# A change to a kernel

A Trainium2 kernel in raw Bass. Each change is traced through the code before it is run; then its result is given, and at the end why.

## The reference

~~~python
import numpy as np
import jax
import jax.numpy as jnp
def _softmax(x, axis=-1):
    return jax.nn.softmax(x, axis=axis)
def _gelu(x):
    return jax.nn.gelu(x, approximate=True)
def _silu(x):
    return jax.nn.silu(x)
def _sigmoid(x):
    return jax.nn.sigmoid(x)
def _layernorm(x, axis=-1, eps=1e-05):
    m = jnp.mean(x, axis=axis, keepdims=True)
    v = jnp.var(x, axis=axis, keepdims=True)
    return (x - m) / jnp.sqrt(v + eps)
def _scatter_add(tgt, idx, src, axis=0):
    return tgt.at[idx].add(src)
def _segment_sum(src, seg, n):
    return jax.ops.segment_sum(src, seg, n)
kernel_name = 'mk_seq_postln_d1_jaxref_r4_f37549'
def setup_inputs(seed: int=0):
    np.random.seed(seed)
    _w = jnp.asarray
    def _L0_attn_setup():
        import jax, jax.numpy as jnp
        import numpy as np
        B, T, H, DK, DV = (4, 512, 256, 256, 256)
        key = jax.random.key(seed)
        ks = jax.random.split(key, 9)
        s = lambda fan_in: 1.0 / np.sqrt(fan_in)
        return {'y_all': jax.random.normal(ks[0], (B, T, H), dtype=jnp.float32), 'Wq': jax.random.uniform(ks[1], (H, DK), jnp.float32, -s(H), s(H)), 'bq': jax.random.uniform(ks[2], (DK,), jnp.float32, -s(H), s(H)), 'Wk': jax.random.uniform(ks[3], (H, DK), jnp.float32, -s(H), s(H)), 'bk': jax.random.uniform(ks[4], (DK,), jnp.float32, -s(H), s(H)), 'Wv': jax.random.uniform(ks[5], (H, DV), jnp.float32, -s(H), s(H)), 'bv': jax.random.uniform(ks[6], (DV,), jnp.float32, -s(H), s(H)), 'Wo': jax.random.uniform(ks[7], (DV, H), jnp.float32, -s(DV), s(DV)), 'bo': jax.random.uniform(ks[8], (H,), jnp.float32, -s(DV), s(DV))}
    _L0_attn_in = _L0_attn_setup()
    def _L0_ffn_setup():
        import jax, jax.numpy as jnp
        import numpy as np
        BLOCK = 16
        _GRID = jnp.array([0.0, 0.5, 1.0, 1.5, 2.0, 3.0, 4.0, 6.0], dtype=jnp.float32)
        _MID = jnp.array([0.25, 0.75, 1.25, 1.75, 2.5, 3.5, 5.0], dtype=jnp.float32)
        def fp4_quant_dequant(x):
            shape = x.shape
            xb = x.reshape(shape[:-1] + (shape[-1] // BLOCK, BLOCK))
            scale = jnp.max(jnp.abs(xb), axis=-1, keepdims=True) / 6.0
            scale = jnp.maximum(scale, jnp.float32(1e-12))
            xn = xb / scale
            idx = jnp.searchsorted(_MID, jnp.abs(xn))
            q = _GRID[idx] * jnp.sign(xn) * scale
            return q.reshape(shape)
        def fp4_linear(x, w):
            xq = fp4_quant_dequant(x)
            wq = fp4_quant_dequant(w)
            return jnp.einsum('bsk,nk->bsn', xq, wq)
        key = jax.random.key(seed)
        k1, k2, k3, k4 = jax.random.split(key, 4)
        H, I = (256, 704)
        x = jax.random.normal(k1, (4, 1024, H), dtype=jnp.float32)
        w_gate = jax.random.normal(k2, (I, H), dtype=jnp.float32) * 0.02
        w_up = jax.random.normal(k3, (I, H), dtype=jnp.float32) * 0.02
        w_down = jax.random.normal(k4, (H, I), dtype=jnp.float32) * 0.02
        return {'x': x, 'w_gate': w_gate, 'w_up': w_up, 'w_down': w_down}
    _L0_ffn_in = _L0_ffn_setup()
    _d = {'L0_attn_y_all': _L0_attn_in['y_all'], 'L0_attn_Wq': _L0_attn_in['Wq'], 'L0_attn_bq': _L0_attn_in['bq'], 'L0_attn_Wk': _L0_attn_in['Wk'], 'L0_attn_bk': _L0_attn_in['bk'], 'L0_attn_Wv': _L0_attn_in['Wv'], 'L0_attn_bv': _L0_attn_in['bv'], 'L0_attn_Wo': _L0_attn_in['Wo'], 'L0_attn_bo': _L0_attn_in['bo'], 'L0_ffn_w_gate': _L0_ffn_in['w_gate'], 'L0_ffn_w_up': _L0_ffn_in['w_up'], 'L0_ffn_w_down': _L0_ffn_in['w_down']}
    _x0 = _d['L0_attn_y_all']
    _d['L0_attn_y_all'] = jax.random.normal(jax.random.fold_in(jax.random.key(seed), 1), (8, 2048, 256), dtype=_x0.dtype)
    del _x0
    return _d
def reference(L0_attn_y_all, L0_attn_Wq, L0_attn_bq, L0_attn_Wk, L0_attn_bk, L0_attn_Wv, L0_attn_bv, L0_attn_Wo, L0_attn_bo, L0_ffn_w_gate, L0_ffn_w_up, L0_ffn_w_down):
    def _L0_attn_ref(y_all, Wq, bq, Wk, bk, Wv, bv, Wo, bo):
        import jax, jax.numpy as jnp
        import numpy as np
        B, T, H, DK, DV = (4, 512, 256, 256, 256)
        dk = Wq.shape[1]
        q = (y_all @ Wq + bq) / jnp.sqrt(jnp.asarray(dk, y_all.dtype))
        k = y_all @ Wk + bk
        v = y_all @ Wv + bv
        scores = jnp.einsum('bqd,bkd->bqk', q, k)
        t = y_all.shape[1]
        causal = jnp.tril(jnp.ones((t, t), dtype=bool))
        scores = jnp.where(causal[None], scores, jnp.asarray(-jnp.inf, scores.dtype))
        w = jax.nn.softmax(scores, axis=-1)
        ctx = jnp.einsum('bqk,bkd->bqd', w, v)
        return ctx @ Wo + bo
    def _L0_ffn_ref(x, w_gate, w_up, w_down):
        import jax, jax.numpy as jnp
        import numpy as np
        BLOCK = 16
        _GRID = jnp.array([0.0, 0.5, 1.0, 1.5, 2.0, 3.0, 4.0, 6.0], dtype=jnp.float32)
        _MID = jnp.array([0.25, 0.75, 1.25, 1.75, 2.5, 3.5, 5.0], dtype=jnp.float32)
        def fp4_quant_dequant(x):
            shape = x.shape
            xb = x.reshape(shape[:-1] + (shape[-1] // BLOCK, BLOCK))
            scale = jnp.max(jnp.abs(xb), axis=-1, keepdims=True) / 6.0
            scale = jnp.maximum(scale, jnp.float32(1e-12))
            xn = xb / scale
            idx = jnp.searchsorted(_MID, jnp.abs(xn))
            q = _GRID[idx] * jnp.sign(xn) * scale
            return q.reshape(shape)
        def fp4_linear(x, w):
            xq = fp4_quant_dequant(x)
            wq = fp4_quant_dequant(w)
            return jnp.einsum('bsk,nk->bsn', xq, wq)
        gate = fp4_linear(x, w_gate)
        y = fp4_linear(x, w_up)
        h = jax.nn.silu(gate) * y
        return fp4_linear(h, w_down)
    x = L0_attn_y_all
    x = _layernorm(x + _L0_attn_ref(x, L0_attn_Wq, L0_attn_bq, L0_attn_Wk, L0_attn_bk, L0_attn_Wv, L0_attn_bv, L0_attn_Wo, L0_attn_bo), axis=-1)
    x = _layernorm(x + _L0_ffn_ref(x, L0_ffn_w_gate, L0_ffn_w_up, L0_ffn_w_down), axis=-1)
    return x
_drawn_inputs = setup_inputs
def setup_inputs(seed=0):
    import zlib
    import numpy as np
    out = dict(_drawn_inputs(seed))
    spreads = {}
    factors = {'L0_attn_Wq': 5.852,
     'L0_attn_bq': 8.0,
     'L0_attn_Wk': 5.786,
     'L0_attn_bk': 64.0,
     'L0_attn_bv': 2.707}
    for name, (base, spread) in spreads.items():
        noise = np.random.default_rng([zlib.crc32(name.encode()), seed]).standard_normal(out[name].shape)
        drawn = base * np.exp(spread * noise) if base else spread * noise
        out[name] = jnp.asarray(drawn.astype(out[name].dtype))
    for name, factor in factors.items():
        out[name] = (out[name] * factor).astype(out[name].dtype)
    return out
~~~

## The kernel

This version passes the check below. Parts that the changes do not touch are left out, as marked.

~~~python
import concourse.bass as bass
from concourse import mybir
from contextlib import ExitStack
F32 = mybir.dt.float32
F32R = mybir.dt.float32r
BF16 = mybir.dt.bfloat16
U32 = mybir.dt.uint32
ALU = mybir.AluOpType
ACT = mybir.ActivationFunctionType
AX = mybir.AxisListType
P = 128
BATCH, SEQ, H, INNER = 8, 2048, 256, 704
KH = H // P
TILES = SEQ // P
CHUNK = 4
ROWS = CHUNK * P
CHUNKS = TILES // CHUNK
BLOCK = 16
HALF = INNER // 2
# ... lines 20 to 25 stand in the diff
NUDGE = 1.0 + 2.0 ** -22
MAGIC = 1.5 * 2.0 ** 22
# ... lines 28 to 30 left out
FFN_TILES = 2 * INNER // P
def groups(i):
    return i // CHUNK + 1
# ... lines 34 to 40 stand in the diff
SETUP_BANKS = 4
GROUPS_BEFORE = [sum(groups(j) for j in range(i)) for i in range(TILES + 1)]
def program(nc, y, Wq, bq, Wk, bk, Wv, bv, Wo, bo, wg, wu, wd, out):
    ctx = ExitStack()
    with ctx:
        def sb(name, shape, dt=F32):
            return ctx.enter_context(nc.sbuf_tensor(name, shape, dt))
# ... lines 48 to 81 stand in the diff
        neg_max = sb("neg_max", [P, 1])
        exp_bias = sb("exp_bias", [P, 2])
# ... lines 84 to 89 left out
        hamax, hinv = (sb(n, [P, INNER // BLOCK]) for n in ("hamax", "hinv"))
        xscale, hscale = sb("xscale", [P, 2, H // BLOCK]), sb("hscale", [P, 2, INNER // BLOCK])
        psS = ctx.enter_context(nc.psum_tensor("psS", [P, CHUNKS * ROWS], F32))
        psA = ctx.enter_context(nc.psum_tensor("psA", [P, ROWS], F32))
        psB = ctx.enter_context(nc.psum_tensor("psB", [P, ROWS], F32))
        psC = ctx.enter_context(nc.psum_tensor("psC", [P, ROWS], F32))
        psO = ctx.enter_context(nc.psum_tensor("psO", [P, ROWS], F32))
        w_loaded = sem("w_loaded")
        ffn_loaded = sem("ffn_loaded")
        consts_set = sem("consts_set")
        prep = sem("prep")
        prep_pe = sem("prep_pe")
# ... lines 102 to 109 left out
        v_done = sem("v_done")
        turned_y = sem("turned_y")
        turned_x = sem("turned_x")
# ... lines 113 to 116 left out
        exp_done = sem("exp_done")
        pT_hi_set = sem("pT_hi_set")
        proj_hi_set = sem("proj_hi_set")
        v_hi_set = sem("v_hi_set")
        yT_hi_set = sem("yT_hi_set")
        xT_hi_set = sem("xT_hi_set")
        hT_hi_set = sem("hT_hi_set")
        silu_done = sem("silu_done")
# ... lines 125 to 127 left out
        pT_lo_set = sem("pT_lo_set")
        proj_lo_set = sem("proj_lo_set")
        v_lo_set = sem("v_lo_set")
        yT_lo_set = sem("yT_lo_set")
        xT_lo_set = sem("xT_lo_set")
# ... lines 133 to 139 left out
        h_scale = sem("h_scale")
        h_abs = sem("h_abs")
        h_magic = sem("h_magic")
        ln2 = sem("ln2")
# ... lines 144 to 150 stand in the diff
        x_quant = sem("x_quant")
        h_quant = sem("h_quant")
# ... lines 153 to 157 left out
        raw_qT, raw_kT, raw_vT = raw_q, raw_k, raw_v
        raw_bvb = raw[:, 2048:2048 + KH * P]
        raw_bkb = raw[:, 2304:2304 + KH * P]
        raw_bo = raw[0:1, 2560:2560 + H]
        raw_ones = raw[0:1, 2816:2816 + P]
        raw_bv, raw_bk, raw_bq = raw[:, 2944:2944 + KH], raw[:, 2946:2946 + KH], raw[:, 2948:2948 + KH]
        FW = FFN_TILES * H
# ... lines 165 to 171 stand in the diff
        w_banks = []
        for k in range(KH):
            for c in range(-(-FFN_TILES // CHUNK)):
                lo, hi = c * CHUNK, min((c + 1) * CHUNK, FFN_TILES)
# ... lines 176 to 185 left out
        value_bank, x_bank = score_bank(2), score_bank(3)
# ... lines 187 to 194 left out
        def blocks(ap, n=BLOCK):
            return ap.rearrange("p (b k) -> p b k", k=n)
# ... lines 197 to 200 left out
        def after_tile(it, t, each=1, more=0):
            return it * (TILES * each) + (t * each + more)
        def after_group(it, t, g):
            on, i = turns(t)
            return it * GROUPS_BEFORE[TILES] + (on * GROUPS_BEFORE[TILES] + GROUPS_BEFORE[i] + g)
        def after_piece(it, c, more):
            return it * (KH * CHUNKS) + (KH * c + more)
        def wait(eng, semaphore, value):
            if not (isinstance(value, int) and value <= 0):
                eng.wait_ge(semaphore, value)
# ... lines 211 to 214 left out
        def exists(tile, end):
            return tile >= 0 and (end is None or tile < end)
        def chunk_work(t, end=None):
# ... lines 218 to 234 stand in the diff
            return it * (16 * CHUNKS // 2) + 16 * (t // CHUNK // 2 + 1)
        def piece_dst(piece, q):
            c, m = piece
# ... lines 238 to 243 left out
        def _(sp):
# ... lines 245 to 277 left out
            for n in range(2):
                sp.wait_ge(y_loaded[n], 16 * (BATCH * CHUNKS // 2))
        @block.gpsimd
        def _(pool):
            pool.memset(ident[:, :], 0.0).then_inc(consts_set, 1)
# ... lines 283 to 302 stand in the diff
            pool.tensor_tensor(up, up, up_magic, ALU.add).then_inc(up_quant, 1)
            pool.wait_ge(up_quant, 2)
# ... lines 305 to 317 stand in the diff
                pool.tensor_tensor(yb[:, t % 2, :], y_in[:, t % (2 * CHUNK), :], vbias[:, :], ALU.add).then_inc(yb_set, 1)
            def quant_div(done, it, t, out, src, inv, n, scale, each, at):
                wait(pool, scale, after_tile(it, t, each, at))
                pool.tensor_tensor(blocks(out), blocks(src), spread(inv, n), ALU.mult).then_inc(done, 1)
# ... lines 322 to 330 left out
            def step(it, t, end=None):
                def has(lag):
                    return exists(t - lag, end)
                if has(4):
                    quant_div(h_quant, it, t - 4, hv, h, hinv[:, :], INNER // BLOCK, h_scale, 4, 4)
                if has(2):
                    quant_div(x_quant, it, t - 2, xv[:, :], nx1[:, (t - 2) % 6, :], xinv[:, :], H // BLOCK,
# ... lines 338 to 345 stand in the diff
                    wait(pool, h_quant, after_tile(it, t - 4, 4, 2))
                    pool.tensor_tensor(hp.bitcast(F32), hv, hp.bitcast(F32), ALU.subtract).then_inc(h_quant, 1)
                    h_times_scale(it, t - 4)
                if has(2):
                    wait(pool, x_magic, after_tile(it, t - 2, more=1))
# ... lines 351 to 365 left out
        def _(act):
            def copy_work(it, kind, which):
                if kind == "pair":
                    wait(act, turned_y, work_counted(it, kind, which))
                    act.activation(yT_hi[:, :, pair_cols(which)], psC[:, :].rearrange("p (k n) -> p k n", k=KH),
                                   ACT.Copy).then_inc(yT_hi_set, 1)
                else:
# ... lines 373 to 386 stand in the diff
            def step(it, t, end=None):
                def has(lag):
                    return exists(t - lag, end)
                on, i = turns(t)
# ... lines 391 to 402 left out
                def silu(a):
                    wait(act, gate_done, after_tile(it, t - 3, 2, a + 1))
                    wait(act, h_done, after_tile(it, t - 4, 2, a + 1))
                    act.activation(gate[:, a * HALF:(a + 1) * HALF], gate_bank(a)[:, 0:HALF],
                                   ACT.Silu).then_inc(silu_done, 1)
# ... lines 408 to 420 stand in the diff
                    act.activation(probs[:, t % 2, 0:(i + 1) * P], psS[:, 0:(i + 1) * P], ACT.Exp,
# ... lines 422 to 439 stand in the diff
                    act.activation(c2[:, t % 2, :], nz2[:, :], ACT.Identity, scale=-1.0, bias=mv2[:, 0:1]).then_inc(c2_set, 1)
                if has(7):
                    wait(act, rstd_set, t - 1)
                    wait(act, c2_set, after_tile(it, t - 7, more=1))
# ... lines 444 to 456 stand in the diff
                                   bias=mv1[:, 0:1]).then_inc(nx1_set, 1)
                if has(3):
# ... lines 459 to 465 left out
        def _(dve):
            count = [0]
            def link(ins):
                count[0] += 1
                ins.then_inc(prep, 1)
                dve.wait_ge(prep, count[0])
            def split(hi, lo, src):
                link(dve.tensor_copy(hi, src))
                link(dve.tensor_tensor(lo, src, hi.bitcast(F32), ALU.subtract))
            def w_scales(w, n, sixth=SIXTH):
                link(dve.tensor_reduce(wamax[:, n, :], blocks(w), AX.X, ALU.max, apply_absolute_value=True))
                link(dve.tensor_scalar(wscale[:, n, :], wamax[:, n, :], sixth, 6e-12 * sixth, ALU.mult, ALU.max))
# ... lines 478 to 501 stand in the diff
            link(dve.tensor_copy(raw_kT, psS[:, ROWS:ROWS + KH * H]))
            link(dve.tensor_copy(raw_vT, psS[:, 2 * ROWS:2 * ROWS + KH * H]))
# ... lines 504 to 509 left out
            w_magics(first, 0)
            assert count[0] == PREP_FIRST_M
# ... lines 512 to 523 stand in the diff
                    wait(dve, yT_hi_set, work_counted(it, kind, which))
                    dve.tensor_tensor(yT_lo[:, :, pair_cols(which)], psC[:, :].rearrange("p (k n) -> p k n", k=KH),
                                      yT_hi[:, :, pair_cols(which)].bitcast(F32), ALU.subtract).then_inc(yT_lo_set, 1)
                else:
                    wait(dve, proj_hi_set, work_counted(it, kind, which))
                    dve.scalar_tensor_tensor(out=piece_dst(which, qT_lo), in0=psC[:, :],
                                             scalar=qbias[:, which[1]:which[1] + 1],
                                             in1=piece_dst(which, qT_hi).bitcast(F32), op0=ALU.add,
                                             op1=ALU.subtract).then_inc(proj_lo_set, 1)
# ... lines 533 to 553 left out
            def step(it, t, end=None):
                def has(lag):
                    return exists(t - lag, end)
# ... lines 557 to 585 left out
                if has(4):
                    gated(t - 4, 1)
                    h_max(t - 4, 1)
                    wait(dve, h_scale, after_tile(it, t - 4, 4, 2))
# ... lines 590 to 603 stand in the diff
                    if has(4):
                        magics(h_magic, h_abs, t - 4, hp)
                if has(0):
                    for c in range(groups(i)):
                        wait(dve, scores_done, after_group(it, t, c + 1))
                        lo, hi = c * ROWS, min((c + 1) * ROWS, (i + 1) * P)
# ... lines 610 to 615 left out
                if has(6):
                    wait(dve, ln2, after_tile(it, t - 6, 3, 1))
                    dve.bn_stats(st2[:, :], nz2[:, :]).then_inc(ln2, 1)
                if has(0):
                    wait(dve, max_merged, after_tile(it, t, more=1))
                    wait(dve, row_shift_set, after_tile(it, t, more=1))
                    shift = row_shift[:, t % 2:t % 2 + 1]
# ... lines 623 to 654 stand in the diff
                    dve.reciprocal(row_inv[:, :], row_sum[:, (t - 1) % 2:(t - 1) % 2 + 1]).then_inc(ln1, 1)
                    wait(dve, pv_group, after_group(it, t, 0))
                    wait(dve, yb_set, after_tile(it, t - 1, more=1))
                    wait(dve, nx1_set, after_tile(it, t - 2, more=1))
# ... lines 659 to 671 left out
                if has(1) or has(6):
                    if has(1):
                        wait(dve, ln1, after_tile(it, t - 1, 4, 4))
                    if has(6):
# ... lines 676 to 683 stand in the diff
                    wait(dve, nx1_set, after_tile(it, t - 1, more=1))
                    block_max(x_scale, nx1[:, (t - 1) % 6, :], xamax[:, :])
# ... lines 686 to 702 left out
        def _(pe):
            def three(dst, a_hi, a_lo, b_hi, b_lo, first, last):
                pe.matmul(dst, a_hi, b_hi, start=first, stop=False)
# ... lines 706 to 712 stand in the diff
                        mm = pe.transpose(psS[:, n * ROWS + m * H + k * P:n * ROWS + m * H + (k + 1) * P],
                                          raw_w[:, k * H + m * P:k * H + (m + 1) * P], ident[:, :])
            mm.then_inc(prep_pe, 1)
            pe.wait_ge(prep, PREP_TURNED)
            def product(dst, a, b, extra=None):
                for k in range(KH):
                    mm = pe.matmul(dst, a(k), b(k), start=(k == 0), stop=(k == KH - 1 and extra is None))
                if extra is not None:
                    mm = pe.matmul(dst, *extra, start=False, stop=True)
                return mm
            def rows_of(w, k):
                return w[:, k * H:(k + 1) * H]
            def block_of(w, k, m):
                return w[:, k * H + m * P:k * H + (m + 1) * P]
            def spread_of(b, k):
                return b[:, k * P:(k + 1) * P]
            for m in range(KH):
                product(psS[:, m * H:(m + 1) * H], lambda k: block_of(raw_qT, k, m), lambda k: rows_of(raw_kT, k))
                product(psS[:, ROWS + m * H:ROWS + (m + 1) * H], lambda k: block_of(raw_vT, k, m),
                        lambda k: rows_of(raw_o, k))
                product(psS[:, 3 * ROWS + m:3 * ROWS + m + 1], lambda k: block_of(raw_kT, k, m),
                        lambda k: raw_bq[:, k:k + 1])
            product(psS[:, 3 * ROWS + KH:3 * ROWS + KH + 1], lambda k: spread_of(raw_bkb, k),
# ... lines 736 to 743 stand in the diff
                    for k in range(KH):
                        for j in range(2):
                            mm = pe.transpose(psC[:, (2 * k + j) * P:(2 * k + j + 1) * P],
                                              y_in[:, which % 4 * 2 + j, k * P:(k + 1) * P], ident[:, :])
                    mm.then_inc(turned_y, 1)
# ... lines 749 to 755 stand in the diff
                    mm.then_inc(proj_done, 1)
            pe.wait_ge(prep, PREP_ATTN)
            for n, work in enumerate(first_work):
# ... lines 759 to 784 left out
            def step(it, t, end=None):
                def has(lag):
                    return exists(t - lag, end)
                on, i = turns(t)
                tp = t - 1
                n = groups(turns(tp)[1]) if has(1) else 0
                ip = turns(tp)[1]
                def scores():
                    wait(pe, proj_lo_set, after_piece(it, t // CHUNK, KH))
# ... lines 794 to 808 stand in the diff
                def turn_p(g, freed):
                    if g < n:
                        if g == 0:
                            wait(pe, exp_done, after_tile(it, tp, more=1))
                        wait(pe, *freed)
                        for j in range(g * CHUNK, min((g + 1) * CHUNK, ip + 1)):
                            mm = pe.transpose(psAB(g)[:, (j % CHUNK) * P:(j % CHUNK + 1) * P],
                                              probs[:, tp % 2, j * P:(j + 1) * P], ident[:, :])
                        mm.then_inc(turned_p, 1)
                def with_v(g):
                    if 0 <= g < n:
                        wait(pe, pT_lo_set, after_group(it, tp, g + 1))
                        if g == 0:
                            wait(pe, v_lo_set, after_tile(it, tp, more=1))
                            if has(6):
                                wait(pe, ln2, after_tile(it, t - 6, 3, 1))
                            else:
                                wait(pe, ln1, after_tile(it, t - 2, 4, 2))
                        slot = (GROUPS_BEFORE[ip] + g) % 2
# ... lines 828 to 834 stand in the diff
                    for j in range(KD):
                        mm = pe.transpose(ps[:, j * P:(j + 1) * P],
                                          hq[:, (t - 5) % 2, a, j * P:(j + 1) * P], ident[:, :])
                    mm.then_inc(turned_h, 1)
                def half(dst, col):
                    for k in range(KH):
                        ks = slice(k * P, (k + 1) * P)
                        mm = three(dst[:, 0:HALF], xT_hi[:, ks], xT_lo[:, ks],
                                   wgu_hi[:, k, col:col + HALF], wgu_lo[:, k, col:col + HALF], k == 0, k == KH - 1)
                    return mm
# ... lines 845 to 905 stand in the diff
                        wait(pe, exp_done, after_tile(it, t, more=1))
                    half(gate_bank(0), 0).then_inc(gate_done, 1)
# ... lines 908 to 945 left out
~~~

## The check

Each version is built for the chip and then run in the instruction-level simulator with its race detector on. The run must end, and the outputs must be finite and agree with the reference within bounds. A version can fail by a data race, a semaphore race, a deadlock, NaN or inf, wrong values, a read of memory that it has not written, or a refusal by the build. The simulator fills memory that was never written with NaN and refuses most reads of bytes that still belong to an earlier tile.

## Change 1, to the kernel above

~~~diff
--- before.py
+++ after.py
@@ -20,6 +20,9 @@
 KD = 3
 HPAD = KD * P
 LAG = 7
+RING = CHUNKS + 1
+V_SLOTS = TILES + 1
+V_COLS = H + 2
 QSCALE = 1.0 / 16.0
 EPS = 1e-5
 SIXTH = 1.0 / 6.0
@@ -34,7 +37,7 @@
 PREP_TURNED = 8
 PREP_SCALES = PREP_TURNED + 4
 PREP_FIRST_M = PREP_SCALES + 7
-PREP_ATTN = PREP_FIRST_M + 8
+PREP_ATTN = PREP_FIRST_M + 9
 PREP_SECOND_M = PREP_ATTN + 2
 PREP_GU = PREP_SECOND_M + 3
 PREP_D = PREP_GU + 10
@@ -48,34 +51,32 @@
         def sem(name):
             return ctx.enter_context(nc.semaphore(name))
         wqk_hi, wqk_lo = sb("wqk_hi", [P, KH, H], F32R), sb("wqk_lo", [P, KH, H], F32R)
-        wvo_hi, wvo_lo = sb("wvo_hi", [P, KH, H], F32R), sb("wvo_lo", [P, KH, H], F32R)
+        wvo_hi, wvo_lo = sb("wvo_hi", [P, KH, V_COLS], F32R), sb("wvo_lo", [P, KH, V_COLS], F32R)
         wgu_hi, wgu_lo = sb("wgu_hi", [P, KH, 2 * INNER], F32R), sb("wgu_lo", [P, KH, 2 * INNER], F32R)
         wd_hi, wd_lo = sb("wd_hi", [P, 2 * KD, H], F32R), sb("wd_lo", [P, 2 * KD, H], F32R)
         qbias = sb("qbias", [P, KH])
-        shift_w = sb("shift_w", [P, H])
         shift_b = sb("shift_b", [P, 1])
         vbias = sb("vbias", [P, H])
         ident, ident_bf = sb("ident", [P, P]), sb("ident_bf", [P, P], BF16)
         mask = sb("mask", [P, P], BF16)
         minus_half = sb("minus_half", [P, 2])
         y_in = sb("y_in", [P, 2 * CHUNK, H])
-        yT_hi, yT_lo = sb("yT_hi", [P, KH, SEQ], F32R), sb("yT_lo", [P, KH, SEQ], F32R)
-        y_shift = sb("y_shift", [P, H])
+        yT_hi, yT_lo = sb("yT_hi", [P, KH, RING * ROWS], F32R), sb("yT_lo", [P, KH, RING * ROWS], F32R)
         qT_hi, qT_lo = sb("qT_hi", [P, 2, KH, ROWS], F32R), sb("qT_lo", [P, 2, KH, ROWS], F32R)
-        v_hi, v_lo = sb("v_hi", [P, TILES, H], F32R), sb("v_lo", [P, TILES, H], F32R)
+        v_hi, v_lo = sb("v_hi", [P, V_SLOTS, H], F32R), sb("v_lo", [P, V_SLOTS, H], F32R)
         pT_hi, pT_lo = sb("pT_hi", [P, 2, ROWS], F32R), sb("pT_lo", [P, 2, ROWS], F32R)
         probs = sb("probs", [P, 2, SEQ])
-        yb = sb("yb", [P, 2, H])
+        late = sb("late", [P, 6, H])
+        yb, xq, c2 = late[:, 0:2, :], late[:, 2:4, :], late[:, 4:6, :]
         z1, nx1 = sb("z1", [P, H]), sb("nx1", [P, 6, H])
         xv, xp = sb("xv", [P, H]), sb("xp", [P, H], F32R)
-        xq = sb("xq", [P, 2, H])
         xT_hi, xT_lo = sb("xT_hi", [P, H], F32R), sb("xT_lo", [P, H], F32R)
         ffn = sb("ffn", [P, 4, INNER])
         gate, h, hv = (ffn[:, n, :] for n in range(3))
         hp = ffn[:, 3, :].bitcast(F32R)
         hq = sb("hq", [P, 2, 2, HPAD])
         hT_hi, hT_lo = sb("hT_hi", [P, 2, HPAD], F32R), sb("hT_lo", [P, 2, HPAD], F32R)
-        nz2, c2, x2 = sb("nz2", [P, H]), sb("c2", [P, 2, H]), sb("x2", [P, 2, H])
+        nz2, x2 = sb("nz2", [P, H]), sb("x2", [P, 2, H])
         chunk_max = sb("chunk_max", [P, CHUNKS])
         table_probe = sb("table_probe", [P, 1])
         row_shift = sb("row_shift", [P, 2])
@@ -144,7 +145,6 @@
         c2_set = sem("c2_set")
         x2_done = sem("x2_done")
         yb_set = sem("yb_set")
-        y_shift_set = sem("y_shift_set")
         row_shift_set = sem("row_shift_set")
         var_set = sem("var_set")
         rstd_set = sem("rstd_set")
@@ -165,7 +165,8 @@
         DW = KH * INNER
         raw_gu = ffn[:, :, :].rearrange("p a n -> p (a n)")
         raw_d = nx1[:, :, :].rearrange("p a n -> p (a n)")[:, 0:DW]
-        w_magic = sb("w_magic", [P, 2, DW])
+        w_magic = (hq[:, :, :, :].rearrange("p s a n -> p (s a n)")[:, 0:DW],
+                   late[:, :, :].rearrange("p a n -> p (a n)")[:, 0:DW])
         wamax, wscale, wdiv, winv = (sb(n, [P, 2, DW // BLOCK]) for n in ("wamax", "wscale", "wdiv", "winv"))
         def setup_bank(n):
             return psS[:, (n % SETUP_BANKS) * ROWS:(n % SETUP_BANKS + 1) * ROWS]
@@ -218,17 +219,16 @@
             c, r = t // CHUNK + 1, t % CHUNK
             if not exists(c * CHUNK, end):
                 return []
-            work = [("pair", 2 * c), ("pair", 2 * c + 1), ("piece", (c, 0)), ("piece", (c, 1))]
-            if c % CHUNKS:
-                return [work[r]]
-            return work if r == CHUNK - 1 else []
+            return [[("pair", 2 * c), ("pair", 2 * c + 1), ("piece", (c, 0)), ("piece", (c, 1))][r]]
         def work_counted(it, kind, which):
             return after_pair(it, which) if kind == "pair" else after_piece(it, which[0], which[1] + 1)
         def work_split(kind):
             return yT_lo_set if kind == "pair" else proj_lo_set
         def pair_cols(pair):
-            n = pair % (TILES // 2)
-            return slice(n * 2 * P, (n + 1) * 2 * P)
+            c, n = divmod(pair, CHUNK // 2)
+            return slice(c % RING * ROWS + n * 2 * P, c % RING * ROWS + (n + 1) * 2 * P)
+        def chunk_cols(c, lo=0, hi=ROWS):
+            return slice(c % RING * ROWS + lo, c % RING * ROWS + hi)
         def after_pair(it, pair):
             return it * (TILES // 2) + pair + 1
         def y_landed(it, t):
@@ -283,20 +283,21 @@
             pool.memset(ident_bf[:, :], 0.0).then_inc(consts_set, 1)
             pool.memset(mask[:, :], 0.0).then_inc(consts_set, 1)
             pool.memset(minus_half[:, :], -0.5).then_inc(consts_set, 1)
-            pool.memset(hq[:, :, :, :], 0.0).then_inc(consts_set, 1)
             pool.memset(raw_ones, 1.0).then_inc(consts_set, 1)
             pool.memset(moments[:, :, :], 1.0).then_inc(consts_set, 1)
             for slot in range(2):
                 pool.memset(x2[:, slot, :], 0.0).then_inc(stored[slot], 16)
+            for w in (wvo_hi, wvo_lo):
+                pool.memset(w[:, :, H + 1:H + 2].bitcast(F32), 0.0).then_inc(consts_set, 1)
             pool.memset(wd_hi[:, :, :].bitcast(F32), 0.0).then_inc(consts_set, 1)
             pool.memset(wd_lo[:, :, :].bitcast(F32), 0.0).then_inc(consts_set, 1)
-            pool.wait_ge(consts_set, 9)
+            pool.wait_ge(consts_set, 10)
             for m in (ident, ident_bf):
                 pool.affine_select(out=m[:, :], in_=m[:, :], compare_op=ALU.not_equal, fill=1.0,
                                    base=0, pattern=[[-1, P]], channel_multiplier=1).then_inc(consts_set, 1)
             pool.affine_select(out=mask[:, :], in_=mask[:, :], compare_op=ALU.is_ge, fill=NEG,
                                base=0, pattern=[[-1, P]], channel_multiplier=1).then_inc(consts_set, 1)
-            up, up_magic = raw_gu[:, DW:FW], w_magic[:, 1, :]
+            up, up_magic = raw_gu[:, DW:FW], w_magic[1]
             pool.wait_ge(prep, PREP_SCALES)
             pool.tensor_tensor(blocks(up), blocks(up), spread(winv[:, 1, :], DW // BLOCK), ALU.mult).then_inc(up_quant, 1)
             pool.wait_ge(prep, PREP_SECOND_M)
@@ -305,13 +306,10 @@
             pool.tensor_tensor(up, up, up_magic, ALU.subtract).then_inc(up_quant, 1)
             pool.wait_ge(up_quant, 3)
             pool.tensor_tensor(blocks(up), blocks(up), spread(wscale[:, 1, :], DW // BLOCK), ALU.mult).then_inc(up_quant, 1)
-            def shift_product(it, t):
+            pool.wait_ge(prep, PREP_D)
+            pool.memset(hq[:, :, :, HALF:HPAD], 0.0).then_inc(consts_set, 1)
+            def residual(it, t):
                 wait(pool, y_loaded[(t // CHUNK) % 2], y_landed(it, t))
-                wait(pool, row_shift_set, after_tile(it, t))
-                pool.tensor_tensor(y_shift[:, :], y_in[:, t % (2 * CHUNK), :], shift_w[:, :],
-                                   ALU.mult).then_inc(y_shift_set, 1)
-            shift_product(0, 0)
-            def residual(it, t):
                 if t % CHUNK == CHUNK - 1:
                     wait(pool, turned_y, after_pair(it, 2 * (t // CHUNK) + 1))
                 wait(pool, ln1, after_tile(it, t - 2, 4, 2))
@@ -338,8 +336,6 @@
                               x_scale, 4, 3)
                 if has(0):
                     residual(it, t)
-                if has(-1):
-                    shift_product(it, t + 1)
                 if has(4):
                     wait(pool, h_magic, after_tile(it, t - 4, more=1))
                     pool.tensor_tensor(hv, hv, hp.bitcast(F32), ALU.add).then_inc(h_quant, 1)
@@ -373,14 +369,9 @@
                     wait(act, proj_done, work_counted(it, kind, which))
                     act.activation(piece_dst(which, qT_hi), psC[:, :], ACT.Identity,
                                    bias=qbias[:, which[1]:which[1] + 1]).then_inc(proj_hi_set, 1)
-            def sum_shift(it, t):
-                wait(act, y_shift_set, after_tile(it, t, more=1))
-                act.activation(y_shift[:, :], y_shift[:, :], ACT.Identity, bias=shift_b[:, :],
-                               accum_out=row_shift[:, t % 2:t % 2 + 1]).then_inc(row_shift_set, 1)
             act.wait_ge(prep, PREP_ATTN)
             for work in first_work:
                 copy_work(0, *work)
-            sum_shift(0, 0)
             for n, (bank, hi, _) in enumerate(w_banks):
                 act.wait_ge(prep_pe, 3 + n)
                 act.activation(hi, bank, ACT.Copy).then_inc(w_hi_set, 1)
@@ -408,13 +399,19 @@
                 def size_of(quant, tile, dst, src, done):
                     wait(act, quant, after_tile(it, tile, 4, 1))
                     act.activation(dst, src, ACT.Abs, scale=SPREAD).then_inc(done, 1)
+                if has(3):
+                    wait(act, turned_x, after_tile(it, t - 3, more=1))
+                    act.activation(xT_hi[:, :], x_bank[:, 0:H], ACT.Copy).then_inc(xT_hi_set, 1)
+                if has(0):
+                    wait(act, v_done, after_tile(it, t, more=1))
+                    act.activation(row_shift[:, t % 2:t % 2 + 1], value_bank[:, H:H + 1], ACT.Identity,
+                                   bias=shift_b[:, :]).then_inc(row_shift_set, 1)
+                    act.activation(v_hi[:, t % V_SLOTS, :], value_bank[:, 0:H], ACT.Copy).then_inc(v_hi_set, 1)
                 copy_p(0)
                 copy_p(1)
                 if has(4):
                     size_of(h_quant, t - 4, hp.bitcast(F32), hv, h_abs)
                 work = chunk_work(t, end)
-                if len(work) > 1:
-                    copy_work(it, *work[0])
                 if has(0):
                     wait(act, max_done, after_tile(it, t, more=1))
                     wait(act, turned_p, after_group(it, t - 1, 0))
@@ -422,18 +419,10 @@
                                    bias=exp_bias[:, t % 2:t % 2 + 1],
                                    accum_out=row_sum[:, t % 2:t % 2 + 1]).then_inc(exp_done, 1)
                 copy_p(2)
-                if len(work) > 1:
-                    copy_work(it, *work[1])
                 copy_p(3)
-                if has(0):
-                    wait(act, v_done, after_tile(it, t, more=1))
-                    act.activation(v_hi[:, i, :], value_bank[:, 0:H], ACT.Copy).then_inc(v_hi_set, 1)
-                if has(3):
-                    wait(act, turned_x, after_tile(it, t - 3, more=1))
-                    act.activation(xT_hi[:, :], x_bank[:, 0:H], ACT.Copy).then_inc(xT_hi_set, 1)
                 if has(2):
                     size_of(x_quant, t - 2, xp[:, :].bitcast(F32), xv[:, :], x_abs)
-                for item in work[0:1] if len(work) == 1 else work[2:3]:
+                for item in work:
                     copy_work(it, *item)
                 if has(6):
                     wait(act, ln2, after_tile(it, t - 6, 3, 3))
@@ -444,13 +433,9 @@
                     wait(act, stored[(t - 7) % 2], 16 * ((t - 7) // 2 + 1))
                     act.activation(x2[:, (t - 7) % 2, :], c2[:, (t - 7) % 2, :], ACT.Identity,
                                    scale=rstd2(t - 7)).then_inc(x2_done, 1)
-                if has(-1):
-                    sum_shift(it, t + 1)
                 if has(5):
                     copy_h(0)
                     copy_h(1)
-                if len(work) > 3:
-                    copy_work(it, *work[3])
                 if has(1):
                     wait(act, ln1, after_tile(it, t - 1, 4, 4))
                     act.activation(nx1[:, (t - 1) % 6, :], z1[:, :], ACT.Identity, scale=-1.0,
@@ -478,24 +463,24 @@
                 link(dve.tensor_scalar(wdiv[:, n, :], wamax[:, n, :], SIXTH * NUDGE, 1e-12 * NUDGE, ALU.mult, ALU.max))
                 link(dve.reciprocal(winv[:, n, :], wdiv[:, n, :]))
             def w_magics(w, n):
-                m = w_magic[:, n, :]
+                m = w_magic[n]
                 link(dve.tensor_scalar(m.bitcast(U32), w.bitcast(U32), EXPONENT, None, ALU.bitwise_and))
                 link(dve.tensor_scalar(m, m, MAGIC, MAGIC, ALU.mult, ALU.max))
             def w_div(w, n):
                 link(dve.tensor_tensor(blocks(w), blocks(w), spread(winv[:, n, :], DW // BLOCK), ALU.mult))
             def w_add(w, n):
-                link(dve.tensor_tensor(w, w, w_magic[:, n, :], ALU.add))
+                link(dve.tensor_tensor(w, w, w_magic[n], ALU.add))
             def w_subtract(w, n):
-                link(dve.tensor_tensor(w, w, w_magic[:, n, :], ALU.subtract))
+                link(dve.tensor_tensor(w, w, w_magic[n], ALU.subtract))
             def w_times_scale(w, n):
                 link(dve.tensor_tensor(blocks(w), blocks(w), spread(wscale[:, n, :], DW // BLOCK), ALU.mult))
             first, second, down = raw_gu[:, 0:DW], raw_gu[:, DW:FW], raw_d
             dve.wait_ge(w_loaded, 16 * 8)
             link(dve.tensor_scalar(raw_bq, raw_bq, QSCALE, None, ALU.mult))
-            dve.wait_ge(consts_set, 9)
+            dve.wait_ge(consts_set, 10)
             for k in range(KH):
                 for spread_b, b in ((raw_bvb, raw_bv), (raw_bkb, raw_bk)):
-                    link(dve.tensor_scalar(spread_b[:, k * P:(k + 1) * P], hq[:, 0, 0, 0:P], b[:, k:k + 1], None,
+                    link(dve.tensor_scalar(spread_b[:, k * P:(k + 1) * P], x2[:, 0, 0:P], b[:, k:k + 1], None,
                                            ALU.add))
             dve.wait_ge(prep_pe, 1)
             link(dve.tensor_scalar(raw_qT, psS[:, 0:KH * H], QSCALE, None, ALU.mult))
@@ -512,12 +497,12 @@
             dve.wait_ge(prep_pe, 2)
             split(wqk_hi[:, :, :].rearrange("p k n -> p (k n)"), wqk_lo[:, :, :].rearrange("p k n -> p (k n)"),
                   psS[:, 0:KH * H])
-            split(wvo_hi[:, :, :].rearrange("p k n -> p (k n)"), wvo_lo[:, :, :].rearrange("p k n -> p (k n)"),
-                  psS[:, ROWS:ROWS + KH * H])
+            split(wvo_hi[:, :, 0:H], wvo_lo[:, :, 0:H], blocks(psS[:, ROWS:ROWS + KH * H], H))
+            split(wvo_hi[:, :, H:H + 1], wvo_lo[:, :, H:H + 1],
+                  blocks(psS[:, 3 * ROWS + KH + 1:3 * ROWS + 2 * KH + 1], 1))
             link(dve.tensor_copy(vbias[:, :], psS[:, 2 * ROWS:2 * ROWS + H]))
-            link(dve.tensor_copy(shift_w[:, :], psS[:, 2 * ROWS + H:3 * ROWS]))
             link(dve.tensor_copy(qbias[:, :], psS[:, 3 * ROWS:3 * ROWS + KH]))
-            link(dve.tensor_scalar(shift_b[:, :], psS[:, 3 * ROWS + KH:3 * ROWS + KH + 1], 1.0 / H, None, ALU.mult))
+            link(dve.tensor_copy(shift_b[:, :], psS[:, 3 * ROWS + KH:3 * ROWS + KH + 1]))
             assert count[0] == PREP_ATTN
             def rest_of_work(it, kind, which):
                 if kind == "pair":
@@ -590,14 +575,22 @@
                     wait(dve, h_quant, after_tile(it, t - 6, 4, 4))
                     dve.tensor_scalar(hscale[:, t % 2, :], hamax[:, :], SIXTH * NUDGE, 1e-12 * NUDGE,
                                       ALU.mult, ALU.max).then_inc(h_scale, 1)
+                if has(4):
+                    wait(dve, h_scale, after_tile(it, t - 4, 4, 3))
+                    dve.reciprocal(hinv[:, :], hscale[:, t % 2, :]).then_inc(h_scale, 1)
+                if has(3):
+                    wait(dve, xT_hi_set, after_tile(it, t - 3, more=1))
+                    dve.tensor_tensor(xT_lo[:, :], x_bank[:, 0:H], xT_hi[:, :].bitcast(F32),
+                                      ALU.subtract).then_inc(xT_lo_set, 1)
+                if has(0):
+                    wait(dve, v_hi_set, after_tile(it, t, more=1))
+                    dve.tensor_tensor(v_lo[:, t % V_SLOTS, :], value_bank[:, 0:H], v_hi[:, t % V_SLOTS, :].bitcast(F32),
+                                      ALU.subtract).then_inc(v_lo_set, 1)
                 if has(6):
                     wait(dve, c2_set, after_tile(it, t - 7, more=1))
                     wait(dve, down_done, after_tile(it, t - 6, more=1))
                     dve.scalar_tensor_tensor(out=nz2[:, :], in0=nx1[:, (t - 6) % 6, :], scalar=rstd1(t - 6),
                                              in1=psO[:, 0:H], op0=ALU.mult, op1=ALU.subtract).then_inc(ln2, 1)
-                if has(4):
-                    wait(dve, h_scale, after_tile(it, t - 4, 4, 3))
-                    dve.reciprocal(hinv[:, :], hscale[:, t % 2, :]).then_inc(h_scale, 1)
                 rest_of_p(0)
                 rest_of_p(1)
                 def h_magics():
@@ -623,32 +616,16 @@
                     dve.tensor_scalar(exp_bias[:, t % 2:t % 2 + 1], neg_max[:, :], shift, shift,
                                       ALU.subtract, ALU.add).then_inc(max_done, 1)
                 work = chunk_work(t, end)
-                def rest_of_v():
-                    if has(0):
-                        wait(dve, v_hi_set, after_tile(it, t, more=1))
-                        dve.tensor_tensor(v_lo[:, i, :], value_bank[:, 0:H], v_hi[:, i, :].bitcast(F32),
-                                          ALU.subtract).then_inc(v_lo_set, 1)
-                def rest_of_x():
-                    if has(3):
-                        wait(dve, xT_hi_set, after_tile(it, t - 3, more=1))
-                        dve.tensor_tensor(xT_lo[:, :], x_bank[:, 0:H], xT_hi[:, :].bitcast(F32),
-                                          ALU.subtract).then_inc(xT_lo_set, 1)
                 if not (has(0) and groups(i) > 1):
                     h_magics()
-                if len(work) > 1:
-                    rest_of_work(it, *work[0])
                 if has(6):
                     wait(dve, ln2, after_tile(it, t - 6, 3, 2))
                     dve.bn_aggr(mv2, st2[:, :]).then_inc(ln2, 1)
                 rest_of_p(2)
-                if len(work) > 1:
-                    rest_of_work(it, *work[1])
                 rest_of_p(3)
-                rest_of_v()
-                rest_of_x()
                 if has(2):
                     magics(x_magic, x_abs, t - 2, xp[:, :])
-                for item in work[0:1] if len(work) == 1 else work[2:3]:
+                for item in work:
                     rest_of_work(it, *item)
                 if has(1):
                     wait(dve, exp_done, after_tile(it, t - 1, more=1))
@@ -676,8 +653,6 @@
                         wait(dve, ln2, after_tile(it, t - 6, 3, 3))
                     wait(dve, rstd_set, t - 1)
                     dve.tensor_scalar(ve[:, :], moments[:, :, 1], EPS, None, ALU.add).then_inc(var_set, 1)
-                if len(work) > 3:
-                    rest_of_work(it, *work[3])
                 if has(3):
                     gated(t - 3, 0)
                 if has(1):
@@ -706,7 +681,7 @@
                 pe.matmul(dst, a_hi, b_lo, start=False, stop=False)
                 return pe.matmul(dst, a_lo, b_hi, start=False, stop=last)
             pe.wait_ge(w_loaded, 16 * 8)
-            pe.wait_ge(consts_set, 12)
+            pe.wait_ge(consts_set, 13)
             for n, raw_w in enumerate((raw_q, raw_k, raw_v)):
                 for k in range(KH):
                     for m in range(KH):
@@ -736,8 +711,10 @@
                     lambda k: raw_bq[:, k:k + 1])
             product(psS[:, 2 * ROWS:2 * ROWS + H], lambda k: spread_of(raw_bvb, k), lambda k: rows_of(raw_o, k),
                     (raw_ones, raw_bo))
-            product(psS[:, 2 * ROWS + H:3 * ROWS], lambda k: spread_of(raw_bkb, k),
-                    lambda k: rows_of(raw_qT, k)).then_inc(prep_pe, 1)
+            for m in range(KH):
+                mm = product(psS[:, 3 * ROWS + KH + 1 + m:3 * ROWS + KH + 2 + m], lambda k: block_of(raw_qT, k, m),
+                             lambda k: raw_bk[:, k:k + 1])
+            mm.then_inc(prep_pe, 1)
             def do_work(it, kind, which):
                 if kind == "pair":
                     wait(pe, y_loaded[(which // 2) % 2], y_landed(it, 2 * which))
@@ -749,7 +726,7 @@
                 else:
                     c, m = which
                     wait(pe, yT_lo_set, after_pair(it, 2 * c + 1))
-                    cols = slice(c % CHUNKS * ROWS, (c % CHUNKS + 1) * ROWS)
+                    cols = chunk_cols(c)
                     for k in range(KH):
                         mm = three(psC[:, :], wqk_hi[:, k, m * P:(m + 1) * P], wqk_lo[:, k, m * P:(m + 1) * P],
                                    yT_hi[:, k, cols], yT_lo[:, k, cols], k == 0, k == KH - 1)
@@ -794,15 +771,20 @@
                     q = slice((i % CHUNK) * P, (i % CHUNK + 1) * P)
                     par = (t // CHUNK) % 2
                     for c in range(groups(i)):
-                        if has(4):
+                        if c == 2:
+                            wait(pe, v_lo_set, after_tile(it, t, more=1))
+                        elif c == 3:
+                            wait(pe, xT_lo_set, after_tile(it, t - 3, more=1))
+                        elif has(4):
                             wait(pe, h_done if c % 2 else silu_done, after_tile(it, t - 4, 2, c // 2 + 1))
                         elif c == 0:
                             wait(pe, exp_done, after_tile(it, t - 1, more=1))
                         lo, hi = c * ROWS, min((c + 1) * ROWS, (i + 1) * P)
+                        keys = chunk_cols(on * CHUNKS + c, 0, hi - lo)
                         diagonal = c == groups(i) - 1
                         for k in range(KH):
                             mm = three(psS[:, lo:hi], qT_hi[:, par, k, q], qT_lo[:, par, k, q],
-                                       yT_hi[:, k, lo:hi], yT_lo[:, k, lo:hi], k == 0, k == KH - 1 and not diagonal)
+                                       yT_hi[:, k, keys], yT_lo[:, k, keys], k == 0, k == KH - 1 and not diagonal)
                         if diagonal:
                             mm = pe.matmul(psS[:, hi - P:hi], ident_bf[:, :], mask[:, :], start=False, stop=True)
                         mm.then_inc(scores_done, 1)
@@ -828,7 +810,8 @@
                         for j in range(g * CHUNK, min((g + 1) * CHUNK, ip + 1)):
                             cols = slice((j % CHUNK) * P, (j % CHUNK + 1) * P)
                             mm = three(psO[:, 0:H], pT_hi[:, slot, cols], pT_lo[:, slot, cols],
-                                       v_hi[:, j, :], v_lo[:, j, :], j == 0, j == ip)
+                                       v_hi[:, (tp - ip + j) % V_SLOTS, :], v_lo[:, (tp - ip + j) % V_SLOTS, :],
+                                       j == 0, j == ip)
                         mm.then_inc(pv_group, 1)
                 def turn_h(a):
                     ps = psA if a == 0 else psB
@@ -845,61 +828,46 @@
                 before = pT_lo_set, after_group(it, t - 1, 0)
                 last_a = (hT_lo_set, after_tile(it, t - 6, 2, 1)) if has(6) else before
                 last_b = (hT_lo_set, after_tile(it, t - 6, 2, 2)) if has(6) else before
-                turn_p(0, last_a)
-                turn_p(1, last_b)
-                if has(0):
-                    scores()
-                work = chunk_work(t, end)
-                def next_chunk(m):
-                    if m < len(work):
-                        if m > 0:
-                            wait(pe, work_split(work[m - 1][0]), work_counted(it, *work[m - 1]))
-                        elif t > 0 and chunk_work(t - 1):
-                            wait(pe, work_split(chunk_work(t - 1)[-1][0]), work_counted(it, *chunk_work(t - 1)[-1]))
-                        do_work(it, *work[m])
-                next_chunk(0)
-                if n > 1:
-                    with_v(0)
-                turn_p(2, (pT_lo_set, after_group(it, tp, 1)))
-                if n > 2:
-                    with_v(1)
-                next_chunk(1)
-                turn_p(3, (pT_lo_set, after_group(it, tp, 2)))
-                def values():
-                    if groups(i) > 2:
-                        wait(pe, exp_done, after_tile(it, t, more=1))
-                    if has(4):
-                        wait(pe, silu_done, after_tile(it, t - 4, 2, 2))
-                    else:
-                        wait(pe, v_lo_set, after_tile(it, t - 1, more=1))
-                    for k in range(KH):
-                        cols = slice(i * P, (i + 1) * P)
-                        mm = three(value_bank[:, 0:H], yT_hi[:, k, cols], yT_lo[:, k, cols],
-                                   wvo_hi[:, k, :], wvo_lo[:, k, :], k == 0, k == KH - 1)
-                    mm.then_inc(v_done, 1)
-                last_first = n == 2 and groups(i) > 2
-                if last_first:
-                    with_v(n - 1)
-                if has(0):
-                    values()
                 if has(3):
                     wait(pe, x_quant, after_tile(it, t - 3, 4, 4))
                     wait(pe, h_done, after_tile(it, t - 4, 2, 2))
                     for k in range(KH):
                         mm = pe.transpose(x_bank[:, k * P:(k + 1) * P], xq[:, (t - 3) % 2, k * P:(k + 1) * P], ident[:, :])
                     mm.then_inc(turned_x, 1)
-                next_chunk(2)
+                if has(0):
+                    if has(4):
+                        wait(pe, silu_done, after_tile(it, t - 4, 2, 2))
+                    else:
+                        wait(pe, v_lo_set, after_tile(it, t - 1, more=1))
+                    for k in range(KH):
+                        cols = chunk_cols(t // CHUNK, t % CHUNK * P, t % CHUNK * P + P)
+                        mm = three(value_bank[:, 0:V_COLS], yT_hi[:, k, cols], yT_lo[:, k, cols],
+                                   wvo_hi[:, k, :], wvo_lo[:, k, :], k == 0, k == KH - 1)
+                    mm.then_inc(v_done, 1)
+                turn_p(0, last_a)
+                turn_p(1, last_b)
+                if has(0):
+                    scores()
+                for kind, which in chunk_work(t, end):
+                    if t > 0:
+                        before = chunk_work(t - 1)[0]
+                        wait(pe, work_split(before[0]), work_counted(it, *before))
+                    do_work(it, kind, which)
+                if n > 1:
+                    with_v(0)
+                turn_p(2, (pT_lo_set, after_group(it, tp, 1)))
+                if n > 2:
+                    with_v(1)
+                turn_p(3, (pT_lo_set, after_group(it, tp, 2)))
                 if n > 3:
                     with_v(2)
-                if not last_first:
-                    with_v(n - 1)
+                with_v(n - 1)
                 if has(5):
                     wait(pe, h_quant, after_tile(it, t - 5, 4, 4))
                     if has(1):
                         wait(pe, pT_lo_set, after_group(it, t, 0))
                     turn_h(0)
                     turn_h(1)
-                next_chunk(3)
                 if has(3):
                     wait(pe, xT_lo_set, after_tile(it, t - 3, more=1))
                     if has(0):
~~~

### Trace

**Step 1. The diff in order.**
- Constants: `RING` = 5, `V_SLOTS` = 17, `V_COLS` = 258. `PREP_ATTN` gains one.
- Buffers: `wvo_*` widen by two columns. `shift_w`, `y_shift`, the old `w_magic` and its own space go. `yT_*` become five-chunk rings, `v_*` have 17 slots, and `yb`, `xq`, `c2` become views of `late`. `w_magic` becomes views of `hq` and `late`.
- `chunk_work`: one item per tile. `pair_cols` and `chunk_cols` index the ring.
- Pool: memsets are reordered, `consts_set` counts are 10 and 13, the `hq` pad memset is late, and `shift_product` is removed.
- ACT: `sum_shift` is removed, and `row_shift` comes from `value_bank` column H. The xT and v copies move first.
- DVE: the splits of `wvo` change, `shift_b` is unscaled, and xT_lo and v_lo move earlier, ahead of `nz2`.
- PE: new setup products land in bank 3. Transposed x and values come before scores, scores get new waits, and `with_v` order is simplified.

**Step 2. Space.** Per partition, yT adds 2*2*512*4 = 8192 B, v adds 2048, and wvo adds 32. Removed are shift_w and y_shift (2048) and w_magic (11264); `late` replaces 6144 with 6144. The sum falls by 3040 B.

**Step 3. Setup counts.** `PREP_ATTN` links: three splits give 6, then vbias, qbias and shift_b give 9, matching `+ 9`. `consts_set`: ident, ident_bf, mask, minus_half, raw_ones, moments, two wvo and two wd make 10; three selects make 13. Both waits match.

**Step 4. Are `x2` zeros ready when DVE reads `x2[:, 0, 0:P]`?** Their memsets increment `stored`, not `consts_set`. DVE waits `consts_set` 10, which needs the last `wd_lo` memset, later in the Pool queue over all partitions. The Trainium skill's GPSIMD page says a core begins N+1 after its share of N, and completion needs every core; completion of the last one therefore covers x2. This rests on queue order rather than a named semaphore. ACT first writes x2 at t = 7, far after.

**Step 5. Aliased magic.** DW = 1408 fits both 1536-element views. Pool reads `w_magic[1]` through `up_quant` 3. Then `pool.wait_ge(prep, PREP_D)` precedes the pad memset and all yb and xq writes. Down's ten links (four scales, two magics, div, add, subtract, scale) equal `PREP_GU + 10`, though the calls are left out. c2 is first written by ACT at t = 6. Could the wait hang? Pool has already issued its four `up_quant` increments, and setup needs nothing later from it. The pads 352:384 are read by `turn_h` after `h_quant`, from later Pool work, by the same queue argument.

**Step 6. Shift column.** Old: sum over n of y[n]*shift_w[n] + shift_b/H. New products compute Σ_k qT[k, m]*bk[k] per partition m, in bank 3 columns 3 and 4; each group ends before the next begins, so clearing bits loses nothing. They are split into `wvo[:, :, H]`. Column H+1 is memset to zero in hi and lo. `blocks(..., 1)` gives [P,2,1]. The matmul writes 258 columns, inside one bank. The bias is unscaled and added once, so the value is the same. ACT may read PSUM and writes SBUF. `row_shift[t%2]` was last read for `max_done` of t-2, on which ACT already waited for exp.

**Step 7. Does a nonzero `it` break mod 5 and mod 17?** Waits such as `wait(act, rstd_set, t - 1)` omit `it`, and `nx1` uses `% 6` with 16 tiles, so t appears global. The driver itself is left out.

**Step 8. yT ring.** At t = 0, pair 2 goes to slot 1; at t = 1 pair 3; at t = 2, 3 the pieces of chunk 1. At t = 12, chunk 4 goes to slot 4, unused. At t = 16, chunk 5 takes slot 0, holding chunk 0, last read by scores(15). ACT writes after `turned_y`, issued after scores(16) on PE, so the reads are over. Scores at t = 16 read `chunk_cols(4)`, slot 4. At t = 127 with an end set, no work exists. Values(t) now precede the `proj_lo_set` wait, but the piece work already waited on `yT_lo_set` for that chunk; chunk 0 had it in `first_work`.

**Step 9. v ring.** At t = 16, v goes to slot 16 while `with_v` reads slots 0 to 15. At t = 17, slot 0 is overwritten only after `v_done` 18, which PE issues after step 16's `with_v`. At t = 32, tp = 31 reads 16..31, and tile 32 replaces tile 15. Sound.

**Step 10. psC.** PE at t > 0 waits for the split of the item at t-1; at t = 0, scores have waited `proj_lo_set` 2. The name `before` is reassigned only after `last_a` and `last_b` are built. Any later use would be in lines left out.

**Step 11. Banks 2 and 3 at the top of a step.** Could exp(t-1) still read them? For t-1 ≥ 3, PE waited `exp_done` of t-1 before `half(gate_bank(0), 0)`. Earlier tiles reach only bank 0. Silu and gated readers of t-4 are covered by `silu_done` 2 and `h_done` 2. Scores c = 2 wait `v_lo_set`, which follows v_hi and row_shift on ACT; c = 3 waits `xT_lo_set`.

**Step 12. DVE order of xT_lo and v_lo is swapped.** Formerly `xT_lo_set` also implied v_lo(t) had finished. Does the later half into bank 2 now race with v_lo? Before the halves PE waits `exp_done` of t; exp follows `max_done`, issued after v_lo on DVE. That line covers it.

**Step 13. Cycles.** Try t = 14, n = 4. PE needs h_done(10, second), early on DVE, and x_quant(11), finished by Pool from step 13. ACT then copies x and v; DVE subtracts; neither needs later PE work. PE turns groups 0 and 1, then scores. ACT and DVE split those groups before exp and max. PE does one psC item whose predecessor is from step 13, then `with_v(0)`, turn 2, `with_v(1)`, turn 3. DVE reaches rest_of_p(2) after max, whose scores are already issued. The cycle does not form. For n = 1 and 2, each group is multiplied once. Removing `y_shift_set` leaves no printed waiter.

**Step 14. Forecast.** No certain fault was found. The riskiest access is the early values matmul into bank 2, closed by `exp_done` of the previous tile and `silu_done` of t-4. Next are x2 and the hq pads, resting on Pool completion order. The version is expected to pass.

Verdict before the run: it passes the check (chance of passing: 83 in 100).

### Result

The version passed the check.

## Why change 1 passed

A near version produced NaN or inf:

~~~text
NonfiniteError: psB has 4096 nan elements, 8.333333333333332%
~~~

From that version to this one:

~~~diff
--- before.py
+++ after.py
@@ -307,4 +307,6 @@
             pool.wait_ge(up_quant, 3)
             pool.tensor_tensor(blocks(up), blocks(up), spread(wscale[:, 1, :], DW // BLOCK), ALU.mult).then_inc(up_quant, 1)
+            pool.wait_ge(prep, PREP_D)
+            pool.memset(hq[:, :, :, HALF:HPAD], 0.0).then_inc(consts_set, 1)
             def residual(it, t):
                 wait(pool, y_loaded[(t // CHUNK) % 2], y_landed(it, t))
~~~

The easiest place to break is the padding of `hq`. The change drops `pool.memset(hq[:, :, :, :], 0.0)` and lets `w_magic[0]` use elements 0:1408 of its 1536 per partition. The last pad, slot 1 and a = 1, is elements 1504:1536: outside that view, and outside the 352 result columns of each half. Only `pool.memset(hq[:, :, :, HALF:HPAD], 0.0)` writes it before `turn_h` reads it, and `pool.wait_ge(prep, PREP_D)` keeps that memset behind the magic's use.

The near version lacks both lines. `turn_h(1)` transposes 384 columns into psB; the 32 pad columns become 32 partitions by 128 columns, 4096 elements, and 4096 of 128 × 384 is the reported 8.333%. The message names psB, as the layout predicts: the other three pads (352:384, 736:768, 1120:1152) lie inside the magic view and hold finite leftovers. That these would be cancelled by zero rows of `wd_hi` and `wd_lo` is likely, not run.

The rule is the checker's: the simulator fills memory never written with NaN, and here the transposes of `turn_h(1)` carried it into psB. In the kernel before the change, the full `hq` memset protected the pads, since `w_magic` had its own buffer.

The trace in hindsight. The forecast was right. Step 5 decided it: the pad memset after `PREP_D` precedes `turn_h`. It asked only about order and hangs, never which pad has no other writer, so it missed that elements 1504:1536 depend on that memset alone; step 14 still listed the pads as a risk. Step 5 rested on left-out calls for the links up to `PREP_D`, step 7 on a left-out driver, and step 10 on unseen later uses of `before`. The pass settles for the simulator the batch wrap, the mod 5 and mod 17 rings, and the absence of a deadlock. It does not settle the chip's ordering in steps 4 and 5.

To carry over. When scratch data is laid over a padded buffer and the buffer's initial memset is removed or moved, list each pad's flat range against the scratch view, and find a write that comes after the scratch use and before the first read that includes the padding.
